# A change to a kernel

A Trainium2 kernel in raw Bass. Each change is traced through the code before it is run; then its result is given, and at the end why.

## The inputs

From the reference program:

~~~python
kernel_name = 'mk_seq_postln_d1_jaxref_r4_1cc643'
_drawn_inputs = setup_inputs
def setup_inputs(seed: int=0):
    np.random.seed(seed)
    _w = jnp.asarray
    def _L0_attn_setup():
        import jax, jax.numpy as jnp
        import numpy as np
        B, T, C = (4, 512, 256)
        H = 16
        D = C // H
        key = jax.random.key(seed)
        k1, k2, k3, k4, k5 = jax.random.split(key, 5)
        s = 0.02
        return {'x': jax.random.normal(k1, (B, T, C), dtype=jnp.float32), 'Wqkv': jax.random.normal(k2, (C, 3 * C), dtype=jnp.float32) * s, 'bqkv': jnp.zeros((3 * C,), dtype=jnp.float32), 'Wout': jax.random.normal(k3, (C, C), dtype=jnp.float32) * s, 'bout': jnp.zeros((C,), dtype=jnp.float32)}
    _L0_attn_in = _L0_attn_setup()
    def _L0_ffn_setup():
        import jax, jax.numpy as jnp
        import numpy as np
        D_IN, D_HID = (256, 1024)
        def _ternary(key, shape):
            return jax.random.randint(key, shape, -1, 2).astype(jnp.float32)
        def _tlin(x, w, s):
            return jnp.einsum('bsi,oi->bso', x, w) * s
        key = jax.random.key(seed)
        ks = jax.random.split(key, 12)
        inv = lambda fan: 1.0 / np.sqrt(fan).astype(np.float32)
        return {'x': jax.random.normal(ks[0], (4, 512, D_IN), dtype=jnp.float32), 'w1_w': _ternary(ks[1], (D_HID, D_IN)), 'w1_s': jax.random.uniform(ks[2], (D_HID,), dtype=jnp.float32) * inv(D_IN), 'w2_w': _ternary(ks[3], (D_HID, D_IN)), 'w2_s': jax.random.uniform(ks[4], (D_HID,), dtype=jnp.float32) * inv(D_IN), 'h1_w': _ternary(ks[5], (D_HID, D_HID)), 'h1_s': jax.random.uniform(ks[6], (D_HID,), dtype=jnp.float32) * inv(D_HID), 'h2_w': _ternary(ks[7], (D_HID, D_HID)), 'h2_s': jax.random.uniform(ks[8], (D_HID,), dtype=jnp.float32) * inv(D_HID), 'w3_w': _ternary(ks[9], (D_IN, D_HID)), 'w3_s': jax.random.uniform(ks[10], (D_IN,), dtype=jnp.float32) * inv(D_HID)}
    _L0_ffn_in = _L0_ffn_setup()
    _d = {'L0_attn_x': _L0_attn_in['x'], 'L0_attn_Wqkv': _L0_attn_in['Wqkv'], 'L0_attn_bqkv': _L0_attn_in['bqkv'], 'L0_attn_Wout': _L0_attn_in['Wout'], 'L0_attn_bout': _L0_attn_in['bout'], 'L0_ffn_w1_w': _L0_ffn_in['w1_w'], 'L0_ffn_w1_s': _L0_ffn_in['w1_s'], 'L0_ffn_w2_w': _L0_ffn_in['w2_w'], 'L0_ffn_w2_s': _L0_ffn_in['w2_s'], 'L0_ffn_h1_w': _L0_ffn_in['h1_w'], 'L0_ffn_h1_s': _L0_ffn_in['h1_s'], 'L0_ffn_h2_w': _L0_ffn_in['h2_w'], 'L0_ffn_h2_s': _L0_ffn_in['h2_s'], 'L0_ffn_w3_w': _L0_ffn_in['w3_w'], 'L0_ffn_w3_s': _L0_ffn_in['w3_s']}
    _x0 = _d['L0_attn_x']
    _d['L0_attn_x'] = jax.random.normal(jax.random.fold_in(jax.random.key(seed), 1), (16, 512, 256), dtype=_x0.dtype)
    del _x0
    return _d
def setup_inputs(seed=0):
    import zlib
    import numpy as np
    out = dict(_drawn_inputs(seed))
    spreads = {'L0_attn_bqkv': (0.0, 0.1), 'L0_attn_bout': (0.0, 0.1)}
    factors = {'L0_attn_Wqkv': 4.786,
     'L0_ffn_w1_w': 8.0,
     'L0_ffn_w1_s': 8.0,
     'L0_ffn_w2_w': 8.0,
     'L0_ffn_w2_s': 8.0,
     'L0_ffn_h1_w': 8.0,
     'L0_ffn_h1_s': 8.0,
     'L0_ffn_h2_w': 8.0,
     'L0_ffn_h2_s': 8.0,
     'L0_ffn_w3_w': 8.0,
     'L0_ffn_w3_s': 8.0}
    for name, (base, spread) in spreads.items():
        noise = np.random.default_rng([zlib.crc32(name.encode()), seed]).standard_normal(out[name].shape)
        drawn = base * np.exp(spread * noise) if base else spread * noise
        out[name] = jnp.asarray(drawn.astype(out[name].dtype))
    for name, factor in factors.items():
        out[name] = (out[name] * factor).astype(out[name].dtype)
    return out
~~~

## The kernel

This version passes the check below. Parts that the changes do not touch are left out, as marked.

~~~python
from contextlib import ExitStack
import numpy as np
import concourse.bass as bass
from concourse import mybir
F32 = mybir.dt.float32
F32R = mybir.dt.float32r
BF16 = mybir.dt.bfloat16
I32 = mybir.dt.int32
ACT = mybir.ActivationFunctionType
ALU = mybir.AluOpType
AX_X = mybir.AxisListType.X
P = 128
B, T, C = 16, 512, 256
H = 16
D = C // H
HID = 1024
SCALE = float(D) ** -0.5
EPS = 1e-5
NEG = -3.0e38
PIECE = 2048
LOW_BITS = 0xFFF
CB = C // P
KB = HID // P
TB = T // P
HALF = T // 2
G = 4
NG = H // G
PAIRS = G // 2
PARTS = 4
# ... lines 30 to 36 stand in the diff
    def add(kind, off, *args):
        steps.append((kind, off, args))
    def exps(g, between):
        e = 0
        for kt in range(TB):
# ... lines 42 to 51 left out
    def hidden(layer, off, half, g, early, after):
        if not early:
            last_pv(g)
            steps.extend(after.get(-1, []))
        for j in range(early, KB):
            add(layer, off, half, j)
            waiting = [(layer, half, k) for k in range(early)] if j == early else []
            for k, unit in enumerate(waiting):
                steps.append(("h_act", off, unit))
                if k == 0:
                    last_pv(g)
            if waiting:
                steps.append(("h_rest", off, waiting.pop(0)))
            add("h_act", off, layer, half, j)
            steps.extend(after.get(j, []))
            steps.extend(("h_rest", off, unit) for unit in waiting)
            add("h_rest", off, layer, half, j)
# ... lines 69 to 87 left out
    exps(1, gated(-1, 0, [(4, 0), (4, 1), (5, 2), (5, 3), (6, 4), (6, 5), (7, 6), (7, 7)],
                  {0: [("qk", 0, (3,)), ("load_xT", 1, ()), m[0]], 1: [("x1_turn", -1, (0,))],
                   2: [("x1_turn", -1, (1,))], 3: [m[1]], 5: [m[2]]}))
# ... lines 91 to 104 stand in the diff
    m = maxes(1, 0)
    add("gu", -1, 1, 0)
# ... lines 107 to 120 left out
    at, banks = 0, {}
    for kind, off, args in STEPS:
# ... lines 123 to 128 left out
BANKS = ring_banks()
def steps_of(i):
    return [s for s in STEPS if i is None or 0 <= i + s[1] < B]
def over(nc, base, name, shape, dt):
    return nc.alloc_sbuf_tensor_at(name, shape, dt, offset=base)
def build(nc, x, xT, w_qk, w_v, w_out, w_ffn, cols_in, b_out, s3, out):
    with ExitStack() as ctx:
        def sb(name, shape, dt=F32):
            return ctx.enter_context(nc.sbuf_tensor(name, shape, dt))
        def psum(name, shape):
            return ctx.enter_context(nc.psum_tensor(name, shape, F32))
        def sem(name):
            return ctx.enter_context(nc.semaphore(name))
# ... lines 142 to 147 left out
        W3 = sb("W3", [P, KB, C], F32R)
        FFN = (W1, W2, H1, H2, W3)
# ... lines 150 to 162 stand in the diff
        low = over(nc, low_at, "low_bits", [P, PIECE], I32)
        Xlo = sb("Xlo", [P, KB, HALF], F32R)
        Yhi = sb("Yhi", [P, KB, HALF], F32R)
# ... lines 166 to 193 stand in the diff
        rs1, rs2 = ln_s[:, 0:TB], ln_s[:, TB:TB + 2]
        mv2 = ln_s[:, TB + 2:TB + 6].rearrange("p (t n) -> p t n", n=2)
# ... lines 196 to 198 left out
        pS = psum("pS", [P, 2, T])
        pM = psum("pM", [P, 2, T])
        pO = psum("pO", [P, T])
        ring = psum("ring", [P, MISC, T])
        raw = [dram(f"raw{n}", w.shape) for n, w in enumerate(w_ffn)]
        qk_d = dram("qk_d", [NG, P, PARTS, T])
        den_d = dram("den_d", [H, T])
# ... lines 206 to 212 stand in the diff
        qk_ready, v_ready, e_ready, m_ready, pv_done = map(sem, ("qk_ready", "v_ready", "e_ready", "m_ready", "pv_done"))
        nt_ready, xt_ready, gu_ready, h_ready = map(sem, ("nt_ready", "xt_ready", "gu_ready", "h_ready"))
        f_ready, y_ready, r_ready = map(sem, ("f_ready", "y_ready", "r_ready"))
        qk_hi, exp_done, tanh_done, x_hi, h_full = map(sem, ("qk_hi", "exp_done", "tanh_done", "x_hi", "h_full"))
        o_out, nm_done, x1_hi, v_copied = map(sem, ("o_out", "nm_done", "x1_hi", "v_copied"))
        qk_lo, m_done, m_split, gated, ffn_full, h_lo = map(sem, ("qk_lo", "m_done", "m_split", "gated", "ffn_full", "h_lo"))
        x1_lo, rc_done, o_norm, ln1, ln2 = map(sem, ("x1_lo", "rc_done", "o_norm", "ln1", "ln2"))
        mask_done, x_lo, xr_ready, ln1_pow, ln2_pow = map(sem, ("mask_done", "x_lo", "xr_ready", "ln1_pow", "ln2_pow"))
        consts, setup_v, setup_t, passed = map(sem, ("consts", "setup_v", "setup_t", "passed"))
        tables = sem("tables")
        LN1, LN2 = 7, 12
# ... lines 224 to 227 left out
        def need(eng, s, n):
            if not (isinstance(n, int) and n <= 0):
                eng.wait_ge(s, n)
# ... lines 231 to 241 stand in the diff
            return T - kt * P
        def m_cols(t):
# ... lines 244 to 246 left out
        def _(sp):
# ... lines 248 to 259 left out
            def move_piece():
# ... lines 261 to 263 left out
                if to_scratch:
                    sp.dma_start(raw[n][rows], w_ffn[n][rows]).then_inc(raw_in, 16)
                else:
# ... lines 267 to 273 stand in the diff
                        sp.wait_ge(qk_ready, b * NG)
# ... lines 275 to 283 stand in the diff
                        for part, src, rows in ((0, c_hi, slice(0, P)), (1, c_hi, slice(0, G * D)), (1, c_lo, slice(G * D, P)),
                                                (2, c_lo, slice(0, G * D)), (2, c_hi, slice(G * D, P))):
                            sp.dma_start(qk_d[g, rows, part], src[rows].bitcast(F32)).then_inc(qk_saved, 16)
                    elif kind == "stack":
                        g, = a
# ... lines 289 to 307 stand in the diff
                    elif kind == "o_out":
                        g, = a
                        sp.wait_ge(o_out, b * NG + g + 1)
# ... lines 311 to 318 left out
                    elif kind == "den":
# ... lines 320 to 322 left out
                        sp.dma_start(dn[:], den_d.rearrange("h (c n) -> (h c) n", n=H * T // P)).then_inc(den_in, 16)
                    elif kind == "rec_save":
                        sp.wait_ge(rc_done, (b + 1) * 3)
# ... lines 326 to 348 stand in the diff
            pool.wait_ge(consts, 6)
            nc.gpsimd.affine_select(out=eye, in_=eye, compare_op=ALU.not_equal, fill=1.0, base=0,
                                    pattern=[[-1, P]], channel_multiplier=1).then_inc(consts, 1)
            tri = mask[:, T - P:T]
            nc.gpsimd.affine_select(out=tri, in_=tri, compare_op=ALU.is_ge, fill=NEG, base=0,
                                    pattern=[[-1, P]], channel_multiplier=1).then_inc(consts, 1)
            for n in range(2):
# ... lines 356 to 383 stand in the diff
                        nc.gpsimd.tensor_tensor(rs1, rs1, minus_half, ALU.pow).then_inc(ln1_pow, 1)
                    elif kind == "ln2":
                        half, = a
                        pool.wait_ge(ln2, b * LN2 + 6 * half + 5)
                        nc.gpsimd.tensor_tensor(rs2, rs2, minus_half[:, 0:2], ALU.pow).then_inc(ln2_pow, 1)
            pipeline(pool, work)
# ... lines 390 to 406 stand in the diff
                        need(act, nm_in, (b * NG + g) * 64)
                        nc.scalar.activation(nm[:], ring[0:NM_ROWS, BANKS[kind, off, a]], ACT.Copy).then_inc(nm_done, 1)
# ... lines 409 to 423 left out
                    elif kind == "o_out":
                        g, = a
                        act.wait_ge(pv_done, b * (NG * TB) + (g + 1) * TB)
# ... lines 427 to 432 stand in the diff
                        act.wait_ge(xt_ready, b * CB + c + 1)
                        need(act, gu_ready, b * (2 * KB))
                        nc.scalar.activation(x1Thi[:, c], ring[:, BANKS[kind, off, a]], ACT.Copy).then_inc(x1_hi, 1)
                    elif kind == "gu":
# ... lines 437 to 443 stand in the diff
                        nc.scalar.activation(th[:, j % 2], ring[:, BANKS[kind, off, a], 0:HALF], ACT.Tanh,
                                             scale=s1_c[:, j:j + 1]).then_inc(tanh_done, 1)
                    elif kind == "ffn_hi":
# ... lines 447 to 453 stand in the diff
                        nc.scalar.activation(loaded, ones_c[0:1],
                                             ACT.Exp if name == "Exp" else ACT.Gelu).then_inc(tables, 1)
                    elif kind == "h_act":
# ... lines 457 to 485 stand in the diff
            dve.wait_ge(setup_t, 1)
            nc.vector.tensor_tensor(b_tot[:], pM[:, 0, 0:C], b_tot[:], ALU.add).then_inc(setup_v, 1)
            tests = [(n, w, at) for n, w in enumerate(FFN) for at in range(0, w.shape[1] * w.shape[2], PIECE)]
# ... lines 489 to 497 left out
            def weight_bits():
                while tests:
                    weight_test()
                dve.wait_ge(setup_v, 5 + n_tests)
# ... lines 502 to 511 stand in the diff
                        n = m_cols(t)
                        nth = b * HEADS + (g * TB + TB - 1 - t) * G + 2 * p
# ... lines 514 to 540 left out
                    elif kind == "gu":
                        half, j = a
                        n = b * (2 * KB) + half * KB + j
                        gate, up = (ring[:, BANKS[kind, off, a], m * HALF:(m + 1) * HALF] for m in range(2))
                        dve.wait_ge(tanh_done, n + 1)
# ... lines 546 to 553 stand in the diff
                        layer, half, j = a
# ... lines 555 to 561 stand in the diff
                        nc.vector.reciprocal(dn[:], dn[:]).then_inc(rc_done, 1)
                        dve.wait_ge(rc_done, b * 3 + 1)
                        nc.vector.tensor_copy(rc[:, 0], dn[:]).then_inc(rc_done, 1)
                        dve.wait_ge(rc_done, b * 3 + 2)
                        nc.vector.tensor_tensor(rc[:, 1], dn[:], rc[:, 0].bitcast(F32), ALU.subtract).then_inc(rc_done, 1)
                    elif kind == "den_turn":
                        for m in range(CB):
                            dve.wait_ge(r_ready, b * CB + m + 1)
                            nc.vector.tensor_tensor(Oc[:, m], Oc[:, m], ring[:, BANKS[kind, off, (m,)]],
# ... lines 571 to 581 stand in the diff
                        st.then_inc(ln1, 1)
                    elif kind == "ln1_stats":
                        dve.wait_ge(ln1, b * LN1 + 4)
                        held(dve)
                        for t in range(TB):
                            mv = nc.vector.bn_aggr(mv1[:, t], st1[:, t])
                        mv.then_inc(ln1, 1)
# ... lines 589 to 618 stand in the diff
                        for t in range(2):
                            mv = nc.vector.bn_aggr(mv2[:, t], st2[:, t])
                        mv.then_inc(ln2, 1)
                        dve.wait_ge(ln2, at + 4)
                        nc.vector.tensor_scalar(rs2, mv2[:, :, 1], EPS, None, ALU.add).then_inc(ln2, 1)
                    elif kind == "ln2":
# ... lines 625 to 637 stand in the diff
                "qk": lambda g: (qk_lo, NG, g + 1),
                "v": lambda kt: (v_copied, TB, kt + 1),
# ... lines 640 to 652 stand in the diff
                        last, last_off, last_a = taken[n]
                        s, per, nth = RELEASE[last](*last_a)
# ... lines 655 to 659 left out
                for kind, off, a in steps:
                    b = i + off
                    if kind == "exp":
                        g, kt, p = a
# ... lines 664 to 685 stand in the diff
                        to = bank(kind, off, a)
                        for t in range(TB):
                            mm = nc.tensor.matmul(to[0:NM_ROWS, t * P:(t + 1) * P], mhl[:, t], ident[:],
                                                  start=True, stop=True)
                        mm.then_inc(nt_ready, 1)
                    elif kind == "pv":
# ... lines 692 to 697 left out
                        pe.wait_ge(mask_done, b * (NG * TB * PAIRS) + e_of(g, kt, PAIRS - 1) + 1)
                        for p in range(PAIRS):
# ... lines 700 to 706 stand in the diff
                        g, = a
                        pe.wait_ge(xT_in, (b + 1) * 16)
                        to = bank(kind, off, a)
# ... lines 710 to 712 left out
                    elif kind == "v":
# ... lines 714 to 718 left out
                        mm.then_inc(v_ready, 1)
                    elif kind == "den_turn":
# ... lines 721 to 727 stand in the diff
                        to = bank(kind, off, a)
                        for t in range(2):
# ... lines 730 to 734 left out
                    elif kind == "x1_turn":
                        c, = a
# ... lines 737 to 743 stand in the diff
                        pe.wait_ge(x1_lo, (b + 1) * CB)
                        tok = slice(half * HALF, (half + 1) * HALF)
                        to = bank(kind, off, a)
# ... lines 747 to 767 left out
                    elif kind == "ffn_out":
                        half, = a
                        to = bank(kind, off, a)
                        for t in range(2):
                            tok = slice(t * P, (t + 1) * P)
                            for k in range(KB):
                                if t == 0 and k in (0, KB - 1):
                                    pe.wait_ge(h_lo, b * 32 + half * 16 + 2 * KB - (k == 0))
                                for m, X in enumerate((Xhi, Xlo)):
                                    w, x_part = parts(W3[:, k], X[:, k, tok])
                                    mm = nc.tensor.matmul(to[:, t * C:(t + 1) * C], x_part, w,
                                                          start=(k == 0 and m == 0), stop=(k == KB - 1 and m == 1))
                        mm.then_inc(f_ready, 1)
# ... lines 781 to 805 stand in the diff
            pe.wait_ge(setup_v, 5 + chunks + 2)
# ... lines 807 to 811 left out
def kernel(**inputs):
# ... lines 813 to 837 left out
    args = {n: nc.dram_tensor(f"in_{n}", v.shape, F32, kind="ExternalInput").ap() for n, v in arrays.items()}
# ... lines 839 to 843 left out
~~~

## The check

Each version is built for the chip and then run in the instruction-level simulator with its race detector on. The run must end, and the outputs must be finite and agree with the reference within bounds. A version can fail by a data race, a semaphore race, a deadlock, NaN or inf, wrong values, a read of memory that it has not written, or a refusal by the build. The simulator fills memory that was never written with NaN and refuses most reads of bytes that still belong to an earlier tile.

## Change 1, to the kernel above

~~~diff
--- before.py
+++ after.py
@@ -30,7 +30,7 @@
 SROWS = PARTS * D
 NM_ROWS = 2 * G
 VW = D + 1
-NP_BUF = 4
+EXP_UNITS = [0, 4, 8, 10, 11]
 MISC = 3
 def plan_iteration():
     steps = []
@@ -91,14 +91,14 @@
     steps.append(m[3])
     add("ffn_hi", -1, 0, KB - 1)
     add("table", 0, "Gelu", 3)
-    hidden("h1", -1, 0, 1, 0, {0: [m[4]], 1: [m[5]], 2: [m[6], ("load_x", 0, ())], 3: [m[7]],
+    hidden("h1", -1, 0, 1, 0, {0: [m[4]], 1: [m[5]], 2: [m[6]], 3: [m[7]],
                                4: [("neg_max", 0, (2,))], 5: [("ln2_stats", -2, (1,))], 6: [("ln2", -2, (1,))]})
     m = maxes(0, 3)
     add("table", 0, "Exp", 4)
     add("qk", 1, 0)
     exps(2, {0: [("h2", -1, (0, 0))], 1: [m[0]], 2: [("h2", -1, (0, 1))], 3: [m[1]], 4: [m[2]], 6: [m[3]]})
     add("table", 0, "Gelu", 5)
-    hidden("h2", -1, 0, 2, 2, {2: [m[4]], 3: [m[5]], 4: [m[6]], 5: [m[7]], 6: [("neg_max", 0, (3,))]})
+    hidden("h2", -1, 0, 2, 2, {2: [m[4], ("load_x", 0, ())], 3: [m[5]], 4: [m[6]], 5: [m[7]], 6: [("neg_max", 0, (3,))]})
     add("table", 0, "Exp", 6)
     add("qk", 1, 1)
     add("ffn_out", -1, 0)
@@ -150,13 +150,15 @@
         Wqk = sb("Wqk", [P, CB, NG, P])
         Wv = sb("Wv", [P, CB, C])
         Wout = sb("Wout", [P, CB, C])
-        Qs = sb("Qs", [P, 2, PAIRS, T], F32R)
+        Qs = sb("Qs", [P, 2, PAIRS, 2, T], F32R)
         Ks = sb("Ks", [P, 2, PAIRS, T], F32R)
         Vo = sb("Vo", [P, TB, H, VW])
         o_at = nc.sbuf_base
         Osb = sb("Osb", [P, T])
         th = over(nc, o_at, "th", [P, 2, HALF], F32)
-        rec = over(nc, o_at, "rec", [2 * H, T], F32R)
+        rec = over(nc, o_at, "rec", [4 * H, T], F32R)
+        dn = over(nc, o_at, "dn", [P, H * T // P], F32)
+        rc = over(nc, o_at + 4 * H * T // P, "rc", [P, 2, H * T // P], F32R)
         Oc = sb("Oc", [P, CB, T])
         low_at = nc.sbuf_base
         Xhi = sb("Xhi", [P, KB, HALF], F32R)
@@ -166,28 +168,24 @@
         Ylo = sb("Ylo", [P, KB, HALF], F32R)
         x1Thi = sb("x1Thi", [P, CB, T], F32R)
         x1Tlo = sb("x1Tlo", [P, CB, T], F32R)
-        g_at = nc.sbuf_base
-        full_g = sb("full_g", [P, 2, HALF])
-        dn = over(nc, g_at, "dn", [P, H * T // P], F32)
-        full_h = sb("full_h", [P, 2, HALF])
-        xr = sb("xr", [P, TB, C])
-        x1 = sb("x1", [P, TB, C])
-        z = sb("z", [P, 2, C])
-        probs = sb("probs", [P, NP_BUF, 2, T])
+        full_h = sb("full_h", [P, HALF])
+        xz = sb("xz", [P, 2, TB, C])
+        probs_a = sb("probs_a", [P, PAIRS, 2, T])
+        probs_b = sb("probs_b", [P, PAIRS, 2, T - P])
         c_hi = sb("c_hi", [P, T], F32R)
         c_lo = sb("c_lo", [P, T], F32R)
         xTs = sb("xTs", [P, CB, T])
+        n_at = nc.sbuf_base
         nm = sb("nm", [NM_ROWS, T], F32R)
+        sel = over(nc, n_at, "sel", [4 * H, CB, P], F32R)
         mask = sb("mask", [P, T], BF16)
         ident = sb("ident", [P, P], F32R)
-        sel = sb("sel", [2 * H, CB, P], F32R)
         b_tot = sb("b_tot", [P, C])
         s3b = sb("s3b", [P, C])
         cols = sb("cols", [P, 40])
         bqk_c, bv_c = cols[:, 0:NG], cols[:, 4:6]
         s1_c, s2_c, sh1_c, sh2_c = (cols[:, 8 * n:8 * n + 8] for n in (1, 2, 3, 4))
         mx, mhl = sb("mx", [P, TB, G]), sb("mhl", [P, TB, 2 * G], F32R)
-        rc = sb("rc", [P, 2, H * T // P], F32R)
         st1, mv1 = sb("st1", [P, TB, 6]), sb("mv1", [P, TB, 2])
         ln_s = sb("ln_s", [P, TB + 18])
         st2 = ln_s[:, TB + 6:TB + 18].rearrange("p (t n) -> p t n", n=6)
@@ -206,7 +204,7 @@
         rec_d = dram("rec_d", [2, H, T])
         xT_in, x_in, params_in, raw_in = map(sem, ("xT_in", "x_in", "params_in", "raw_in"))
         weights_in = [sem(f"weights_in{n}") for n in range(len(FFN))]
-        const_rows, osb_set = sem("const_rows"), sem("osb_set")
+        const_rows, osb_set, pads = sem("const_rows"), sem("osb_set"), sem("pads")
         qk_saved, nm_in, o_moved = map(sem, ("qk_saved", "nm_in", "o_moved"))
         stack_in = [sem("stack_in0"), sem("stack_in1")]
         den_in, rec_saved, rec_in, stored = map(sem, ("den_in", "rec_saved", "rec_in", "stored"))
@@ -231,11 +229,22 @@
         def held(eng):
             eng.sem_inc(passed, 1)
         def pipeline(eng, body):
-            for i in range(-1, B + 2):
-                body(i, steps_of(i))
+            for i in (-1, 0, 1, 2):
+                body(i, steps_of(i), i % 2)
+            with nc.Fori(3, B - 2, 2, engines=bass.OrderedEngineSet([eng.engine]), hint_back_edge=True) as i:
+                for n in range(2):
+                    body(i + n, steps_of(None), (3 + n) % 2)
+            for i in (B - 1, B, B + 1):
+                body(i, steps_of(i), i % 2)
         def e_of(g, kt, p):
             return (g * TB + kt) * PAIRS + p
+        def unit_of(g, kt, p, s):
+            wide = 2 * p + s if kt < 2 else p if kt == 2 else 0
+            return g * EXP_UNITS[-1] + EXP_UNITS[kt] + wide
+        def probs_of(kt, p):
+            return (probs_b if kt % 2 else probs_a)[:, p]
         HEADS = NG * TB * G
+        UNITS = NG * EXP_UNITS[-1]
         def u_of(kind, half, j):
             return (2 * half + (kind == "h2")) * KB + j
         def e_cols(kt):
@@ -267,7 +276,7 @@
                     sp.wait_ge(raw_in, 16 * len(pieces))
                     sp.dma_start(FFN[n][:, k:k + blocks].bitcast(F32),
                                  raw[n][rows].rearrange("(k p) n -> p k n", p=P)).then_inc(weights_in[n], 16)
-            def move(i, steps):
+            def move(i, steps, odd):
                 for kind, off, a in steps:
                     b = i + off
                     if kind == "load_xT" and not (isinstance(b, int) and b == 0):
@@ -275,9 +284,9 @@
                         held(sp)
                         sp.dma_start(xTs[:], xT[bass.ds(b, 1)].rearrange("a (c p) t -> p (a c) t", p=P)).then_inc(xT_in, 16)
                     elif kind == "load_x":
-                        need(sp, ln1, b * LN1)
+                        need(sp, stored, (b - 1) * 32)
                         held(sp)
-                        sp.dma_start(xr[:], x[bass.ds(b, 1)].rearrange("a (t p) c -> p (a t) c", p=P)).then_inc(x_in, 16)
+                        sp.dma_start(xz[:, (odd + off) % 2], x[bass.ds(b, 1)].rearrange("a (t p) c -> p (a t) c", p=P)).then_inc(x_in, 16)
                     elif kind == "qk":
                         g, = a
                         sp.wait_ge(qk_lo, b * NG + g + 1)
@@ -289,19 +298,21 @@
                         slot = g % 2
                         sp.wait_ge(qk_saved, (b * NG + g + 1) * SAVES)
                         held(sp)
-                        need(sp, e_ready, b * HEADS + (g - 1) * TB * G)
+                        need(sp, e_ready, b * UNITS + (g - 1) * EXP_UNITS[-1])
                         if g < 2 and isinstance(b, int) and b == 0:
                             sp.wait_ge(const_rows, 16 * NG)
                         held(sp)
-                        for dst, qk in ((Qs, 0), (Ks, 1)):
-                            rows = qk_d[g, qk * G * D:(qk + 1) * G * D].rearrange("(p s d) r n -> (s d r) p n", p=PAIRS, s=2)
-                            sp.dma_start(dst[:, slot].bitcast(F32), rows).then_inc(stack_in[slot], 16)
+                        q_rows = qk_d[g, 0:G * D].rearrange("(p s d) r n -> s (d r) p n", p=PAIRS, s=2)
+                        for s in range(2):
+                            sp.dma_start(Qs[SROWS * s:SROWS * (s + 1), slot, :, s].bitcast(F32), q_rows[s]).then_inc(stack_in[slot], 16)
+                        sp.dma_start(Ks[:, slot].bitcast(F32), qk_d[g, G * D:P].rearrange(
+                            "(p s d) r n -> (s d r) p n", p=PAIRS, s=2)).then_inc(stack_in[slot], 16)
                     elif kind == "neg_max":
                         g, = a
                         sp.wait_ge(nm_done, b * NG + g + 1)
                         for j in range(G):
                             at = 64 * (j % 2) + PARTS - 1
-                            sp.dma_start(Qs[at:at + PARTS + 1:PARTS, g % 2, j // 2].bitcast(F32),
+                            sp.dma_start(Qs[at:at + PARTS + 1:PARTS, g % 2, j // 2, j % 2].bitcast(F32),
                                          nm[j:NM_ROWS:G].bitcast(F32)).then_inc(nm_in, 16)
                         for _ in range(min(6, len(weight_moves))):
                             move_piece()
@@ -326,23 +337,24 @@
                         sp.dma_start(rec_d.rearrange("a h (c n) -> (h c) a n", n=H * T // P), rc[:].bitcast(F32)).then_inc(rec_saved, 16)
                     elif kind == "rec_load":
                         sp.wait_ge(rec_saved, (b + 1) * 16)
-                        sp.dma_start(rec[:].bitcast(F32), rec_d.rearrange("a h n -> (a h) n")).then_inc(rec_in, 16)
+                        sp.dma_start(rec[2 * H:4 * H].bitcast(F32), rec_d.rearrange("a h n -> (a h) n")).then_inc(rec_in, 16)
                     elif kind == "ln2":
                         half, = a
                         sp.wait_ge(ln2, b * LN2 + 6 * half + 6)
                         held(sp)
                         sp.dma_start(out[bass.ds(b, 1)].rearrange("a (t p) c -> p (a t) c", p=P)[:, 2 * half:2 * half + 2],
-                                     z[:]).then_inc(stored, 16)
-            for i in range(-1, B + 2):
-                move(i, steps_of(i))
+                                     xz[:, (odd + off) % 2, 2 * half:2 * half + 2]).then_inc(stored, 16)
+            pipeline(sp, move)
             sp.wait_ge(stored, B * 32)
         @block.gpsimd
         def _(pool):
-            eye = probs[:, 0, 1, 0:P]
+            eye = probs_a[:, 0, 1, 0:P]
             nc.gpsimd.memset(eye, 0.0).then_inc(consts, 1)
             nc.gpsimd.memset(mask[:], 0.0).then_inc(consts, 1)
-            heads = probs[0:2 * H, 0, 0, 0:C].rearrange("h (e d) -> h e d", d=D)
-            nc.gpsimd.memset(probs[0:2 * H, 0, 0, 0:C], 0.0).then_inc(consts, 1)
+            heads = probs_a[2 * H:4 * H, 0, 0, 0:C].rearrange("h (e d) -> h e d", d=D)
+            pool.wait_ge(consts, 2)
+            nc.gpsimd.memset(probs_a[2 * H:4 * H, 0, 0, 0:C], 0.0).then_inc(consts, 1)
+            pool.wait_ge(consts, 3)
             nc.gpsimd.memset(minus_half, -0.5).then_inc(consts, 1)
             nc.gpsimd.memset(ones_c, 1.0).then_inc(consts, 1)
             nc.gpsimd.memset(Vo[:], 1.0).then_inc(consts, 1)
@@ -356,28 +368,28 @@
                 pool.wait_ge(consts, 8 + n)
                 nc.gpsimd.affine_select(out=heads, in_=heads, compare_op=ALU.not_equal, fill=1.0, base=-n * H,
                                         pattern=[[-1, H], [0, D]], channel_multiplier=1).then_inc(consts, 1)
-            def work(i, steps):
+            def work(i, steps, odd):
                 for kind, off, a in steps:
                     b = i + off
                     if kind == "exp":
                         g, kt, p = a
-                        e = e_of(g, kt, p)
-                        pool.wait_ge(exp_done, b * HEADS + 2 * e + 2)
+                        pool.wait_ge(exp_done, b * UNITS + unit_of(g, kt, p, 1) + 1)
                         held(pool)
-                        tri_p = probs[:, e % NP_BUF, :, 0:P]
+                        tri_p = probs_of(kt, p)[:, :, 0:P]
                         nc.gpsimd.affine_select(out=tri_p, in_=tri_p, compare_op=ALU.is_ge, fill=0.0, base=0,
                                                 pattern=[[0, 2], [1, P]], channel_multiplier=-1).then_inc(mask_done, 1)
                     elif kind == "ffn_hi":
                         half, j = a
                         pool.wait_ge(x_hi, b * (2 * KB) + half * KB + j + 1)
-                        nc.gpsimd.tensor_tensor(Xlo[:, j], full_g[:, j % 2], Xhi[:, j].bitcast(F32),
+                        nc.gpsimd.tensor_tensor(Xlo[:, j], th[:, j % 2], Xhi[:, j].bitcast(F32),
                                                 ALU.subtract).then_inc(x_lo, 1)
                     elif kind == "load_x":
                         if isinstance(b, int) and b == 0:
                             pool.wait_ge(setup_v, 4)
                         pool.wait_ge(x_in, (b + 1) * 16)
                         for t in range(TB):
-                            add_b = nc.gpsimd.tensor_tensor(xr[:, t], xr[:, t], b_tot[:], ALU.add)
+                            row = xz[:, (odd + off) % 2, t]
+                            add_b = nc.gpsimd.tensor_tensor(row, row, b_tot[:], ALU.add)
                         add_b.then_inc(xr_ready, 1)
                     elif kind == "ln1_stats":
                         pool.wait_ge(ln1, b * LN1 + 6)
@@ -390,17 +402,29 @@
         @block.scalar
         def _(act):
             act.wait_ge(consts, 5)
-            def work(i, steps):
+            def work(i, steps, odd):
                 for kind, off, a in steps:
                     b = i + off
                     if kind == "exp":
                         g, kt, p = a
-                        e, n = e_of(g, kt, p), e_cols(kt)
+                        n = e_cols(kt)
                         need(act, pv_done, b * (NG * TB) + g * TB + kt - 1)
-                        for s in range(2):
-                            act.wait_ge(e_ready, b * HEADS + 2 * e + s + 1)
-                            nc.scalar.activation(probs[:, e % NP_BUF, s, 0:n], pS[:, s, 0:n], ACT.Exp,
-                                                 scale=SCALE).then_inc(exp_done, 1)
+                        if kt < 2:
+                            for s in range(2):
+                                u = unit_of(g, kt, p, s)
+                                act.wait_ge(e_ready, b * UNITS + u + 1)
+                                nc.scalar.activation(probs_of(kt, p)[:, s, 0:n], pS[:, u % 2, 0:n], ACT.Exp,
+                                                     scale=SCALE).then_inc(exp_done, 1)
+                        elif kt == 2 or p == PAIRS - 1:
+                            u = unit_of(g, kt, p, 0)
+                            act.wait_ge(e_ready, b * UNITS + u + 1)
+                            if kt == 2:
+                                dst = probs_of(kt, p)[:, :, 0:n]
+                                src = pS[:, u % 2].rearrange("k (s n) -> k s n", s=2)
+                            else:
+                                dst = probs_b[:, :, :, 0:n].rearrange("k p s n -> k (p s) n")
+                                src = pS[:, u % 2].rearrange("k (e n) -> k e n", e=G)
+                            nc.scalar.activation(dst, src, ACT.Exp, scale=SCALE).then_inc(exp_done, 1)
                     elif kind == "neg_max":
                         g, = a
                         act.wait_ge(nt_ready, b * NG + g + 1)
@@ -427,6 +451,8 @@
                         need(act, o_moved, (b * NG + g) * 80)
                         if g == 0:
                             need(act, r_ready, b * CB)
+                        elif g % 2:
+                            need(act, x_lo, (b - 1) * (2 * KB) + (g + 1) // 2 * KB)
                         nc.scalar.activation(Osb[:], pO[:], ACT.Copy).then_inc(o_out, 1)
                     elif kind == "x1_turn":
                         c, = a
@@ -437,7 +463,7 @@
                         half, j = a
                         n = half * KB + j
                         act.wait_ge(gu_ready, b * (2 * KB) + n + 1)
-                        need(act, ffn_full, b * (2 * KB) + n - 1)
+                        need(act, x_lo, b * (2 * KB) + n - 1)
                         if j == 0:
                             groups = (b + 1) * NG + 2 * half + 1
                             act.wait_ge(o_moved, (min(groups, B * NG) if isinstance(b, int) else groups) * 80)
@@ -447,7 +473,7 @@
                         half, j = a
                         act.wait_ge(ffn_full, b * (2 * KB) + half * KB + j + 1)
                         need(act, f_ready, b * 2 + half)
-                        nc.scalar.activation(Xhi[:, j], full_g[:, j % 2], ACT.Copy).then_inc(x_hi, 1)
+                        nc.scalar.activation(Xhi[:, j], th[:, j % 2], ACT.Copy).then_inc(x_hi, 1)
                     elif kind == "table":
                         name, n = a
                         need(act, tables, b * TABLES + n)
@@ -457,29 +483,31 @@
                         kind, half, j = a
                         u = u_of(kind, half, j)
                         act.wait_ge(h_ready, b * 32 + u + 1)
-                        need(act, h_lo, b * 32 + u - 1)
+                        need(act, h_lo, b * 32 + u)
                         src = ring[:, BANKS[kind, off, (half, j)], 0:HALF]
                         if kind == "h1":
                             hi, sc = Yhi[:, j], sh1_c[:, j:j + 1]
                         else:
                             hi, sc = Xhi[:, j], sh2_c[:, j:j + 1]
                         nc.scalar.activation(hi, src, ACT.Gelu, scale=sc)
-                        nc.scalar.activation(full_h[:, u % 2], src, ACT.Gelu, scale=sc).then_inc(h_full, 1)
+                        nc.scalar.activation(full_h[:], src, ACT.Gelu, scale=sc).then_inc(h_full, 1)
             pipeline(act, work)
         @block.vector
         def _(dve):
             nc.vector.memset(Osb[0:G * D], 0.0).then_inc(osb_set, 1)
             nc.vector.memset(Osb[G * D:P], 1.0).then_inc(osb_set, 1)
             nc.vector.memset(pO[:], 0.0)
+            for s in range(2):
+                nc.vector.memset(Qs[SROWS * (1 - s):SROWS * (2 - s), :, :, s].bitcast(F32), 0.0).then_inc(pads, 1)
             nc.vector.memset(ring[:], 0.0).then_inc(setup_v, 1)
             dve.wait_ge(params_in, 16 * N_PARAMS)
             dve.wait_ge(consts, N_CONSTS)
-            eye = probs[:, 0, 1, 0:P]
+            eye = probs_a[:, 0, 1, 0:P]
             nc.vector.tensor_copy(ident[:], eye)
-            nc.vector.tensor_copy(sel[:].rearrange("h c n -> h (c n)"), probs[0:2 * H, 0, 0, 0:C])
+            nc.vector.tensor_copy(sel[2 * H:4 * H].rearrange("h c n -> h (c n)"), probs_a[2 * H:4 * H, 0, 0, 0:C])
             nc.vector.tensor_scalar(s1_c, s1_c, 0.5, None, ALU.mult).then_inc(setup_v, 1)
             for c in range(CB):
-                spread = nc.vector.tensor_scalar(full_g[:, c, 0:P], eye, 0.0, bv_c[:, c:c + 1], ALU.mult, ALU.add)
+                spread = nc.vector.tensor_scalar(th[:, c, 0:P], eye, 0.0, bv_c[:, c:c + 1], ALU.mult, ALU.add)
             spread.then_inc(setup_v, 1)
             dve.wait_ge(setup_v, 3)
             nc.vector.tensor_tensor(s2_c, s2_c, s1_c, ALU.mult)
@@ -502,10 +530,12 @@
                 nc.vector.tensor_reduce(lowmax, low[:], AX_X, ALU.max).then_inc(setup_v, 1)
                 dve.wait_ge(setup_t, 2)
                 nc.vector.tensor_copy(flag, pM[0:1, 0, 0:1]).then_inc(setup_v, 1)
-            def work(i, steps):
+            def work(i, steps, odd):
+                if isinstance(i, int) and i == 1:
+                    weight_bits()
                 for kind, off, a in steps:
                     b = i + off
-                    if tests and i == 0 and (kind == "neg_max" and a[0] != 1 or kind == "max" and off == 1):
+                    if tests and isinstance(i, int) and i == 0 and (kind == "neg_max" and a[0] != 1 or kind == "max" and off == 1):
                         weight_test()
                     if kind == "max":
                         g, t, p = a
@@ -546,8 +576,7 @@
                         nc.vector.scalar_tensor_tensor(out=th[:, j % 2], in0=th[:, j % 2], scalar=1.0, in1=up,
                                                        op0=ALU.add, op1=ALU.mult).then_inc(gated, 1)
                         dve.wait_ge(gated, n + 1)
-                        need(dve, x_lo, n - 1)
-                        nc.vector.scalar_tensor_tensor(out=full_g[:, j % 2], in0=gate,
+                        nc.vector.scalar_tensor_tensor(out=th[:, j % 2], in0=gate,
                                                        scalar=s2_c[:, j:j + 1], in1=th[:, j % 2],
                                                        op0=ALU.mult, op1=ALU.mult).then_inc(ffn_full, 1)
                     elif kind == "h_rest":
@@ -555,7 +584,7 @@
                         u = u_of(layer, half, j)
                         dve.wait_ge(h_full, b * 32 + u + 1)
                         hi, lo = (Yhi[:, j], Ylo[:, j]) if layer == "h1" else (Xhi[:, j], Xlo[:, j])
-                        nc.vector.tensor_tensor(lo, full_h[:, u % 2], hi.bitcast(F32), ALU.subtract).then_inc(h_lo, 1)
+                        nc.vector.tensor_tensor(lo, full_h[:], hi.bitcast(F32), ALU.subtract).then_inc(h_lo, 1)
                     elif kind == "rec_save":
                         dve.wait_ge(den_in, (b + 1) * 16)
                         need(dve, rec_saved, b * 16)
@@ -571,11 +600,12 @@
                                                     ALU.mult).then_inc(o_norm, 1)
                     elif kind == "y":
                         half, = a
-                        rows = xr[:, 2 * half:2 * half + 2]
+                        xr = xz[:, (odd + off) % 2]
+                        two = xr[:, 2 * half:2 * half + 2]
                         dve.wait_ge(y_ready, b * 2 + half + 1)
                         dve.wait_ge(xr_ready, b + 1)
-                        nc.vector.tensor_tensor(rows, ring[:, BANKS[kind, off, a]].rearrange("p (t c) -> p t c", c=C),
-                                                rows, ALU.add).then_inc(ln1, 1)
+                        nc.vector.tensor_tensor(two, ring[:, BANKS[kind, off, a]].rearrange("p (t c) -> p t c", c=C),
+                                                two, ALU.add).then_inc(ln1, 1)
                         dve.wait_ge(ln1, b * LN1 + 2 * half + 1)
                         for t in (2 * half, 2 * half + 1):
                             st = nc.vector.bn_stats(st1[:, t], xr[:, t])
@@ -589,30 +619,29 @@
                         dve.wait_ge(ln1, b * LN1 + 5)
                         nc.vector.tensor_scalar(rs1, mv1[:, :, 1], EPS, None, ALU.add).then_inc(ln1, 1)
                     elif kind == "ln1":
+                        xr = xz[:, (odd + off) % 2]
                         dve.wait_ge(ln1_pow, b + 1)
-                        need(dve, xt_ready, b * CB)
-                        need(dve, ln2, (b - 1) * LN2 + 8)
                         for t in range(TB):
-                            row = nc.vector.tensor_scalar(x1[:, t], xr[:, t], mv1[:, t, 0:1], rs1[:, t:t + 1],
+                            row = nc.vector.tensor_scalar(xr[:, t], xr[:, t], mv1[:, t, 0:1], rs1[:, t:t + 1],
                                                           ALU.subtract, ALU.mult)
                         row.then_inc(ln1, 1)
                     elif kind == "ffn_out":
                         half, = a
                         at = b * LN2 + 6 * half
+                        f = ring[:, BANKS[kind, off, a]].rearrange("p (t c) -> p t c", c=C)
+                        two = xz[:, (odd + off) % 2, 2 * half:2 * half + 2]
                         dve.wait_ge(f_ready, b * 2 + half + 1)
-                        need(dve, stored, (b * 2 + half) * 16)
                         for t in range(2):
-                            scaled = nc.vector.tensor_tensor(z[:, t], ring[:, BANKS[kind, off, a], t * C:(t + 1) * C],
-                                                             s3b[:], ALU.mult)
+                            scaled = nc.vector.tensor_tensor(f[:, t], f[:, t], s3b[:], ALU.mult)
                         scaled.then_inc(ln2, 1)
                         dve.wait_ge(ln2, at + 1)
-                        nc.vector.tensor_tensor(z[:], z[:], x1[:, 2 * half:2 * half + 2], ALU.add).then_inc(ln2, 1)
+                        nc.vector.tensor_tensor(two, f, two, ALU.add).then_inc(ln2, 1)
                     elif kind == "ln2_stats":
                         half, = a
                         at = b * LN2 + 6 * half
                         dve.wait_ge(ln2, at + 2)
                         for t in range(2):
-                            st = nc.vector.bn_stats(st2[:, t], z[:, t])
+                            st = nc.vector.bn_stats(st2[:, t], xz[:, (odd + off) % 2, 2 * half + t])
                         st.then_inc(ln2, 1)
                         dve.wait_ge(ln2, at + 3)
                         held(dve)
@@ -625,13 +654,11 @@
                         half, = a
                         dve.wait_ge(ln2_pow, b * 2 + half + 1)
                         for t in range(2):
-                            row = nc.vector.tensor_scalar(z[:, t], z[:, t], mv2[:, t, 0:1], rs2[:, t:t + 1],
+                            out_row = xz[:, (odd + off) % 2, 2 * half + t]
+                            row = nc.vector.tensor_scalar(out_row, out_row, mv2[:, t, 0:1], rs2[:, t:t + 1],
                                                           ALU.subtract, ALU.mult)
                         row.then_inc(ln2, 1)
-            for i in range(-1, B + 2):
-                work(i, steps_of(i))
-                if i == 0:
-                    weight_bits()
+            pipeline(dve, work)
         @block.tensor
         def _(pe):
             RELEASE = {
@@ -640,13 +667,13 @@
                 "gu": lambda half, j: (ffn_full, 2 * KB, half * KB + j + 1),
                 "h1": lambda half, j: (h_full, 32, u_of("h1", half, j) + 1),
                 "h2": lambda half, j: (h_full, 32, u_of("h2", half, j) + 1),
-                "ffn_out": lambda half: (ln2, LN2, 6 * half + 1),
+                "ffn_out": lambda half: (ln2, LN2, 6 * half + 2),
                 "y": lambda half: (ln1, LN1, 2 * half + 1),
                 "x1_turn": lambda c: (x1_lo, CB, c + 1),
                 "neg_max": lambda g: (nm_done, NG, g + 1),
                 "den_turn": lambda m: (o_norm, CB, m + 1),
             }
-            def iteration(i, steps, taken, general):
+            def iteration(i, steps, odd, taken, general):
                 def bank(kind, off, a):
                     n = BANKS[kind, off, a]
                     if n in taken:
@@ -664,22 +691,30 @@
                         n, slot = e_cols(kt), g % 2
                         if kt == 0 and p == 0:
                             pe.wait_ge(nm_in, (b * NG + g + 1) * 64)
-                        for s in range(2):
-                            need(pe, exp_done, b * HEADS + 2 * e_of(g, kt, p) + s - 1)
-                            rows = slice(SROWS * s, SROWS * (s + 1))
-                            nc.tensor.matmul(pS[:, s, 0:n], Ks[rows, slot, p, kt * P:(kt + 1) * P],
-                                             Qs[rows, slot, p, kt * P:T], start=True, stop=True).then_inc(e_ready, 1)
+                        keys = [Ks[:, slot, m, kt * P:(kt + 1) * P] for m in range(PAIRS)]
+                        if kt < 2:
+                            for s in range(2):
+                                u = unit_of(g, kt, p, s)
+                                need(pe, exp_done, b * UNITS + u - 1)
+                                nc.tensor.matmul(pS[:, u % 2, 0:n], keys[p], Qs[:, slot, p, s, kt * P:T],
+                                                 start=True, stop=True).then_inc(e_ready, 1)
+                        elif kt == 2 or p == PAIRS - 1:
+                            u = unit_of(g, kt, p, 0)
+                            need(pe, exp_done, b * UNITS + u - 1)
+                            for k, m in enumerate((p,) if kt == 2 else range(PAIRS)):
+                                mm = nc.tensor.matmul(pS[:, u % 2, 2 * n * k:2 * n * (k + 1)], keys[m],
+                                                      Qs[:, slot, m, :, kt * P:T], start=True, stop=True)
+                            mm.then_inc(e_ready, 1)
                     elif kind == "max":
                         g, t, p = a
                         n, slot = m_cols(t), g % 2
                         nth = b * HEADS + (g * TB + TB - 1 - t) * G + 2 * p
                         if t == TB - 1 and p == 0:
-                            pe.wait_ge(stack_in[slot], (b * 2 + g // 2 + 1) * 32)
+                            pe.wait_ge(stack_in[slot], (b * 2 + g // 2 + 1) * 48)
                         for s in range(2):
                             need(pe, m_done, nth + s - 1)
-                            rows = slice(SROWS * s, SROWS * (s + 1))
-                            nc.tensor.matmul(pM[:, s, 0:n], Qs[rows, slot, p, t * P:(t + 1) * P],
-                                             Ks[rows, slot, p, 0:n], start=True, stop=True).then_inc(m_ready, 1)
+                            nc.tensor.matmul(pM[:, s, 0:n], Qs[:, slot, p, s, t * P:(t + 1) * P],
+                                             Ks[:, slot, p, 0:n], start=True, stop=True).then_inc(m_ready, 1)
                     elif kind == "neg_max":
                         g, = a
                         pe.wait_ge(m_split, 2 * (b * NG + g + 1))
@@ -700,7 +735,7 @@
                             for s in range(2):
                                 j = 2 * p + s
                                 mm = nc.tensor.matmul(pO[32 * j:32 * j + VW, kt * P:T], Vo[:, kt, G * g + j],
-                                                      probs[:, e_of(g, kt, p) % NP_BUF, s, 0:n],
+                                                      probs_of(kt, p)[:, s, 0:n],
                                                       start=(kt == 0), stop=(kt == TB - 1))
                         mm.then_inc(pv_done, 1)
                     elif kind == "qk":
@@ -721,7 +756,7 @@
                         pe.wait_ge(rec_in, (b + 1) * 16)
                         for m in range(CB):
                             to = bank(kind, off, (m,))
-                            nc.tensor.matmul(to, sel[:, m], rec[:], start=True, stop=True).then_inc(r_ready, 1)
+                            nc.tensor.matmul(to, sel[2 * H:4 * H, m], rec[2 * H:4 * H], start=True, stop=True).then_inc(r_ready, 1)
                     elif kind == "y":
                         half, = a
                         pe.wait_ge(o_norm, (b + 1) * CB)
@@ -737,7 +772,7 @@
                         pe.wait_ge(ln1, (b + 1) * LN1)
                         to = bank(kind, off, a)
                         for t in range(TB):
-                            mm = nc.tensor.transpose(to[:, t * P:(t + 1) * P], x1[:, t, c * P:(c + 1) * P], ident[:].bitcast(F32))
+                            mm = nc.tensor.transpose(to[:, t * P:(t + 1) * P], xz[:, (odd + off) % 2, t, c * P:(c + 1) * P], ident[:].bitcast(F32))
                         mm.then_inc(xt_ready, 1)
                     elif kind == "gu":
                         half, j = a
@@ -781,25 +816,23 @@
                 for n, (kind, off, a) in taken.items():
                     taken[n] = (kind, off - 1, a)
             def ffn_iterations(taken, general):
-                if not general:
-                    for i in range(1, B + 2):
-                        iteration(i, steps_of(i), taken, general)
-                    return
                 for i in (1, 2):
-                    iteration(i, steps_of(i), taken, general)
-                with pe.Fori(3, B - 1) as i:
-                    iteration(i, steps_of(None), taken, general)
+                    iteration(i, steps_of(i), i % 2, taken, general)
+                with nc.Fori(3, B - 2, 2, engines=bass.OrderedEngineSet([pe.engine]), hint_back_edge=True) as i:
+                    for n in range(2):
+                        iteration(i + n, steps_of(None), (3 + n) % 2, taken, general)
                 for i in (B - 1, B, B + 1):
-                    iteration(i, steps_of(i), taken, general)
+                    iteration(i, steps_of(i), i % 2, taken, general)
             pe.wait_ge(params_in, 16 * N_PARAMS)
             pe.wait_ge(setup_v, 3)
             for c in range(CB):
-                mm = nc.tensor.matmul(pM[:, 0, 0:C], full_g[:, c, 0:P], Wout[:, c], start=(c == 0), stop=(c == CB - 1))
+                mm = nc.tensor.matmul(pM[:, 0, 0:C], th[:, c, 0:P], Wout[:, c], start=(c == 0), stop=(c == CB - 1))
             mm.then_inc(setup_t, 1)
             pe.wait_ge(setup_v, 4)
+            pe.wait_ge(pads, 2)
             taken = {}
             for i in (-1, 0):
-                iteration(i, steps_of(i), taken, False)
+                iteration(i, steps_of(i), i % 2, taken, False)
             chunks = sum(w.shape[1] * w.shape[2] // PIECE for w in FFN)
             pe.wait_ge(setup_v, 5 + chunks + 1)
             nc.tensor.matmul(pM[0:1, 0, 0:1], lowmax, ones_c, start=True, stop=True).then_inc(setup_t, 1)
~~~

### Trace

1. Hunks in order.
- `NP_BUF` is replaced by `EXP_UNITS`. `load_x` moves from the h1 block to the h2 block.
- `Qs` gains an axis of 2. `rec`, `dn`, `rc` and `th` lie over `Osb`. `full_g` goes, `full_h` is single, `xz` replaces `xr`, `x1` and `z`, `probs` splits in two, and `sel` lies over `nm`.
- Semaphore `pads` is added. `pipeline` uses `Fori`, with a parity argument.
- SP: `load_x` waits on `stored`, there are three stack DMAs, and `rec` moves to rows 32–63.
- Pool: `heads` moves to rows 32–63 and two waits are added. `Xlo` reads `th`.
- ACT: exps are merged for `kt` 2 and 3. There are new waits on `x_lo` and `h_lo`.
- DVE: `Qs` pads are zeroed, `spread` goes to `th`, the gated product and LN are in place, and `ffn_out` scales in PSUM.
- PE: full-height matmuls, 48 per stack, `ln2` release +2, and setup reads `th`.

2. Space. `Qs` grows 8 KiB. `full_g` frees 2 KiB, `full_h` 1, `xr`/`x1`/`z` become `xz` (10 to 8), `probs` goes 16 to 14, `sel` frees 1 and `rc` 0.5. The net is about −0.5 KiB.

3. Loop. `Fori(3, B - 2, 2)` with B=16 gives i=3,5,…,13, so bodies 3 to 14; 15, 16 and 17 follow in Python. Offsets reach b=15 at i=14 with +1 and b=1 at i=3 with −2, both inside 0..15. Parity `(3 + n) % 2` is 1 then 0, which matches.

4. Exp units. `kt` 0 and 1 give 4 each, 2 gives 2, 3 gives 1, so 11 per group and 44 per batch. PE's `need(pe, exp_done, b * UNITS + u - 1)` means units up to u−2 are read, and the bank is `u % 2`. For `kt` 2 the row is 2·256=512 columns, one bank. For `kt` 3 two matmuls of 256 columns share a bank, each with start. Could the second spoil the first? The Trainium skill on PSUM says the flag clears bits, not data, and neither half accumulates further. Closed.

5. Probability buffers. `probs_b` is 384 wide; `kt` 1 needs 384 and `kt` 3 needs 128. ACT waits for `g * TB + kt - 1`, so `kt`−2 has been read by `pv`. Pool at `kt` 3, p=0 waits for the one unit that PE and ACT issue at p=1; neither waits on Pool between, so no cycle.

6. `Qs` pads. For s=0 rows 64–127 are zeroed, for s=1 rows 0–63, and PE waits `pads` 2. The Q DMAs fill rows 64s..64s+63 of plane s. Maxima go to rows 64·(j%2)+3 and +7 of plane j%2. Three DMAs give 48, matched by `* 48`. Slot reuse waits `b * UNITS + (g - 1) * 11`, the end of group g−2.

7. `xz`. The load of b overwrites b−2 and needs `stored` (b−1)·32, every store through b−2. The last is issued by `("ln2", -2, (1,))` in h1 of the same iteration, before the moved `load_x` in h2, so SP does not wait on its own later DMA. `ffn_out` now reads the bank in its second op; release `6 * half + 2` covers it. Its operands are PSUM plus SBUF, one PSUM input each, legal.

8. `full_h` single. `need(act, h_lo, b * 32 + u)` holds the next write until the earlier `h_rest`. With early=2 the order is h_act 0, h_act 1, h_rest 0, h_act 2, `after[2]`, h_rest 1. ACT's h_act 2 waits for DVE's h_rest 1, which follows a `max` fed by PE; PE has already issued the third h2 and needs only `m_done` there. No cycle shows.

9. Bytes over `Osb` in the steady state. `th` takes 2048 bytes, `dn` 0–255, `rc` 256–767, `rec` rows 32–63. Tanh half 0 waits for group 0 moved; `o_out` g=1 waits `x_lo` through half 0; Tanh half 1 waits for group 2; `o_out` g=3 waits `x_lo` through half 1. `rec_load` follows `rec_saved`, which follows `rc_done`. `o_out` g=0 waits `r_ready`. These alternations close; the `den` wait lines are left out.

10. `sel` over `nm`: `nm` uses rows 0–7, `sel` rows 32–63. Both matmul operands start at 32, a legal row group.

11. `Osb` in setup. DVE starts with `nc.vector.memset(Osb[0:G * D], 0.0).then_inc(osb_set, 1)` and the 1.0 half. Those are the constant rows of part 3 (Q 0, K 1), with `const_rows` counting 16·NG=64, four DMAs. The lines that issue them are left out, but the pair `osb_set`/`const_rows` and the 0/1 halves fix their source as `Osb`. Does anything now overwrite `Osb` before those reads end?

12. It does. `spread = nc.vector.tensor_scalar(th[:, c, 0:P], ...)` for c=0,1 writes bytes 0–511 and 1024–1535 of each partition at `o_at`, inside `Osb`. Formerly the target was `full_g`, separate memory. DVE's waits before it are `params_in` (16·`N_PARAMS`) and `consts`. Neither is incremented by the constant-row DMAs, and no wait on `const_rows` stands in DVE's setup, which is printed whole there.

13. Could `params_in` imply it? It would if SP waited for `const_rows` before issuing a parameter load. SP's first stack carries `sp.wait_ge(const_rows, 16 * NG)` under `b == 0`, which would be pointless after an earlier wait. The Trainium skill's DMA page says transfers on one engine or queue are not ordered by completion. That stack wait protected the old first overwriter, ACT's `o_out` at b=0, through stack, max and exp; the setup write is ahead of all that.

14. The consequence, if a DMA reads late, is bias values in the Q zeros and the K ones; the detector need not see that, if the accesses are unordered. PE's setup matmul reads `th` after `setup_v` 3, which is ordered.

15. Weighing. Loop counts, exp units, `xz` and padding close. The finding is the `spread` write to `th` against the constant-row DMA reads of `Osb` at the start of the run, with no ordering in any printed line. It precedes anything else. The reservation is the hidden SP setup. The forecast is a data race there.

Verdict before the run: it fails with a data race (chance of passing: 35 in 100).

### Result

The version deadlocked.

~~~text
DeadlockException: Deadlock detected!
simulate(): machine quiescent with 29 timeline(s) still parked — deadlock:
  core 0 I-1165: parked on SemWait { wait: SyncWait { sync_type: semaphore, id: 134, ant_name: Some("exp_done"), wait_mode: sem_ge_imm, wait_value: Some(66), wait_reg: None }, receive_overhead_ns: 8 }
  core 0 I-16677: parked on SemWait { wait: SyncWait { sync_type: semaphore, id: 153, ant_name: Some("mask_done"), wait_mode: sem_ge_imm, wait_value: Some(48), wait_reg: None }, receive_overhead_ns: 29 }
  core 0 I-2377: parked on SemWait { wait: SyncWait { sync_type: semaphore, id: 154, ant_name: Some("x_lo"), wait_mode: sem_ge_imm, wait_value: Some(4), wait_reg: None }, receive_overhead_ns: 8 }
  core 0 I-287: parked on SemWait { wait: SyncWait { sync_type: semaphore, id: 138, ant_name: Some("o_out"), wait_mode: sem_ge_imm, wait_value: Some(6), wait_reg: None }, receive_overhead_ns: 0 }
  core 0 I-5631: parked on SemWait { wait: SyncWait { sync_type: semaphore, id: 135, ant_name: Some("tanh_done"), wait_mode: sem_ge_imm, wait_value: Some(6), wait_reg: None }, receive_overhead_ns: 7 }
[cut]
~~~

## Trying a fix

The printed lines name no engines and are cut after five, but the numbers fit. Pool waits for `exp_done` 66 = 44 + 21 + 1: batch 1, `g` 1, `kt` 3. At `p` 0 `unit_of` already names the unit that PE and ACT issue only at `p` 1. ACT waits for `x_lo` 4 = n - 1, the gate of n = 5 for batch 0, which the list (6, 4), (6, 5) likely puts between those two steps. `x_lo` 4 is Pool's `ffn_hi` 3, likely behind its blocked exp step. So Pool and ACT wait for each other; DVE (`tanh_done` 6), PE (`mask_done` 32 + 16) and SP (`o_out` 6) follow. Step 5 looked only for waits on masks. Pool must wait where the merged unit is issued, still giving two `mask_done` counts; PE and ACT then stay unchanged.

~~~diff
--- before.py
+++ after.py
@@ -374,9 +374,12 @@
                     if kind == "exp":
                         g, kt, p = a
+                        if kt == TB - 1 and p < PAIRS - 1:
+                            continue
                         pool.wait_ge(exp_done, b * UNITS + unit_of(g, kt, p, 1) + 1)
                         held(pool)
-                        tri_p = probs_of(kt, p)[:, :, 0:P]
-                        nc.gpsimd.affine_select(out=tri_p, in_=tri_p, compare_op=ALU.is_ge, fill=0.0, base=0,
-                                                pattern=[[0, 2], [1, P]], channel_multiplier=-1).then_inc(mask_done, 1)
+                        for m in (range(PAIRS) if kt == TB - 1 else (p,)):
+                            tri_p = probs_of(kt, m)[:, :, 0:P]
+                            nc.gpsimd.affine_select(out=tri_p, in_=tri_p, compare_op=ALU.is_ge, fill=0.0, base=0,
+                                                    pattern=[[0, 2], [1, P]], channel_multiplier=-1).then_inc(mask_done, 1)
                     elif kind == "ffn_hi":
                         half, j = a
~~~

Pool now passes the first `kt` 3 step and reaches `ffn_hi` 3, so ACT gets `x_lo` 4 and can issue the merged exp. `mask_done` still gains 32 per batch, and `pv` waits only for the last pair's count, so no count or byte changes. Remaining risk: a later fault in the looped iterations, which the run never reached, or in the shared `Osb` bytes, and the setup write of step 12. That leaves a pass likelier than not. Chance of passing: 77 in 100.

The patched version passed the check.

The run confirms that the cycle is gone and that no other fault in this version stops the check; the patched version was not run on a chip. The patch cures the fault and gives up nothing, since the merged unit never existed before the `p` 1 step. Issuing it at `p` 0 in PE and ACT would be another place, but that was not run. The first try guessed, as its "likely" says, where the left-out `gated` puts its steps. Its "looked only for waits on masks" is false: step 5 denied any wait on Pool. Its "no count or byte changes" is too wide: Pool now skips `held(pool)` at the first `kt` 3 step, so `passed` gains one increment less per group. No printed line waits on `passed`.

## Why change 1 failed

The deciding rule, from the code, is that each engine meets its waits in program order, so a wait on work issued at a later step is safe only if the issuer can reach that step without work that the waiter has queued behind that wait. Before the change each pair had its own exps, issued at the same step that Pool waited in, and ACT's "gu" waited for DVE's `ffn_full`. A chip would hang too: the Trainium skill's page on debugging hangs lists an unsatisfiable set of semaphore waits as a cause.

The trace in hindsight. Step 5 went wrong. It stated that "neither waits on Pool between, so no cycle". That was assumed: the change itself makes ACT wait on Pool in "gu", by replacing `ffn_full` with `need(act, x_lo, b * (2 * KB) + n - 1)`. The printed list given to `gated` puts gate units inside `exps(1, ...)`, so a wait on Pool between the two `kt` 3 steps had to be sought. Step 9 used `x_lo` only for the `Osb` overlay and missed this wait. Step 15 carried the error on when it listed the exp units among the parts that close.

Steps 12 to 15 forecast a race of `spread` on `th` with the constant-row reads of `Osb`. The patched version keeps those lines, and its run reported no race, so the forecast is refuted for this check. Step 13 inferred from a later `const_rows` wait that no earlier ordering existed, which does not follow, since the SP setup lines are left out.

To carry over. When several steps of a loop are merged into one instruction issued at the last of them, check every engine that still waits for it at an earlier step, and whether the issuing engine waits in between on work queued behind that wait.
